# A change to a kernel

A Trainium2 kernel in raw Bass. Each change is traced through the code before it is run; then its result is given, and at the end why.

## The inputs

From the reference program:

~~~python
kernel_name = 'mk_adj_resnorm_d2_adj_r2_12ec9a'
~~~

The reference program's inputs, by name, type and shape:

~~~text
x: float32 [4096, 128]
adj: float32 [4096, 4096]
L0_gnn_gcn_w: float32 [128, 128]
L0_gnn_gcn_b: float32 [128]
L0_gnn_ln_g: float32 [128]
L0_gnn_ln_b: float32 [128]
L0_gnn_w_in: float32 [128, 512]
L0_gnn_conv_w: float32 [256, 4]
L0_gnn_conv_b: float32 [256]
L0_gnn_w_xp: float32 [256, 40]
L0_gnn_w_dt: float32 [8, 256]
L0_gnn_b_dt: float32 [256]
L0_gnn_A_log: float32 [256, 16]
L0_gnn_D_skip: float32 [256]
L0_gnn_w_out: float32 [256, 128]
L1_gnn_x2: float32 [4096, 128]
L1_gnn_eps1: float32 [1]
L1_gnn_eps2: float32 [1]
L1_gnn_W1: float32 [3, 128, 128]
L1_gnn_b1: float32 [3, 128]
L1_gnn_W2: float32 [3, 128, 128]
L1_gnn_b2: float32 [3, 128]
L1_gnn_Wm: float32 [128, 256]
L1_gnn_bm: float32 [128]
~~~

## The kernel

This version passes the check below. Parts that the changes do not touch are left out, as marked.

~~~python
import concourse.bass as bass
from concourse import mybir
from contextlib import ExitStack
F32 = mybir.dt.float32
ALU = mybir.AluOpType
ACT = mybir.ActivationFunctionType
P = 128
N = 4096
D = 128
T = 512
NC = N // T
JT = T // P
G = 2
Q = 32
S = 16
R = 8
KC = 4
HALO = KC - 1
L = 3
NBLK = N // T
RING = 4
SLOTS = 4
SLOTS_C = 3
AHEAD = 2
KEEP = 5
EPS = 1e-5
PIECES = 2
STAGES = 4
MOVES_0 = 2
WARM, WARM_W = 2, 256
LOG_EXP = "natural_log_exp_and_others"
ROW_B = 16
ROW_DT = (0, 64)
XP = 64
XP_ROWS = 16 + 2 * S
PACK = {}
_at = 0
for _n, _w in (("gcn_w", D), ("w_in", 4 * P), ("w_xp", G * (R + 2 * S)), ("w_out", G * D),
               ("W1", L * D), ("W2", L * D), ("Wm", 2 * D),
               ("ln_g", 1), ("ln_b", 1), ("conv_w", G * KC), ("conv_b", G),
               ("D_skip", G), ("A_log", G * S), ("b1", L), ("b2", L)):
    PACK[_n] = (_at, _at + _w)
    _at += _w
PACK_W = _at
def row(what, n, columns):
    return [(what, n, m) for m in columns]
ALL = range(NBLK)
ONE, X, X2, X1, DOUBLE = ("x", "x2"), ("x",), ("x2",), ("x1",), ("x2", "x1")
def mixed(*lists):
    return [b for q in range(max(len(p) for p in lists)) for p in lists for b in p[q:q + 1]]
RAMP = row(X, 0, ALL)
FILL_BLOCKS = row(X, 1, ALL)
FILL = {"gcn": 10, "in_x": 7, "x_proj": 3, "dt": 12}
CHUNK_BLOCKS = [
    [(("x2", "x"), 2, 0)] + row(ONE, 2, ALL[1:]) + row(ONE, 3, ALL[:2]),
    row(ONE, 3, ALL[2:]) + row(ONE, 4, ALL[:4]),
    row(ONE, 4, ALL[4:]) + row(X, 5, ALL) + row(X1, 2, (0, 1)) + row(X, 6, (0,)) + row(X1, 3, (0, 1)),
    row(X, 6, (1,)) + row(X1, 4, (0, 1)) + mixed(row(X, 6, ALL[2:]), row(X2, 0, ALL[3:])) + row(DOUBLE, 0, ALL[:3]),
    row(X, 7, (0,)) + row(DOUBLE, 1, (0, 1)) + mixed(row(X, 7, ALL[1:]), row(X2, 1, ALL[4:])) + row(DOUBLE, 1, (2, 3)),
    row(DOUBLE, 5, ALL[:4]) + row(X2, 5, (5, 6)) + row(DOUBLE, 5, (4,)) + row(X2, 5, (7,))
    + row(X1, 2, (2, 3, 4)) + row(X1, 4, (2, 3, 4)) + row(X1, 3, (2, 3, 4)),
    row(DOUBLE, 6, (0,)) + row(X1, 7, (0, 1)) + row(DOUBLE, 6, ALL[1:5]) + row(X2, 6, (6, 7)) + row(DOUBLE, 6, (5,))
    + row(X1, 0, (3, 4, 5)) + row(X1, 1, (4, 5)),
    row(X2, 7, (0, 1)) + row(DOUBLE, 7, ALL[2:6]) + row(X2, 7, (7,)) + row(DOUBLE, 7, (6,))
    + row(X1, 2, (5, 6)) + row(X1, 3, (5, 6)) + row(X1, 4, (5, 6)),
]
AFTER_BLOCKS = row(X1, 0, (6,)) + row(X1, 1, (6,)) + row(X1, 6, (6,)) + row(X1, 5, (5, 6))
TAIL_BLOCKS = [b for n in range(NC) for b in row(X1, n, (NC - 1,))]
X2_ROWS = (2, 3, 4, 0, 1, 5, 6, 7)
X1_FIRST = (0, 1, 5, 6)
SUMS = [("two", 2, (0, 1)), ("two", 3, (0, 1)),
        ("two", 4, (0, 1)), ("two", 0, (0, 1, 2)),
        ("two", 1, (0, 1)), ("two", 1, (2, 3)),
        ("x", 5, (0, 1, 2, 3, 4)), ("x", 2, (2, 3, 4)), ("two", 4, (2, 3, 4)), ("x", 3, (2, 3, 4)),
        ("two", 7, (0, 1)), ("x", 6, (0, 1, 2, 3, 4, 5)), ("two", 0, (3, 4, 5)), ("x", 1, (4, 5)),
        ("x", 7, (2, 3, 4, 5, 6)), ("two", 2, (5, 6)), ("x", 3, (5, 6)), ("two", 4, (5, 6)),
        ("x", 0, (6,)), ("x2", 1, (6,)), ("two", 6, (6,)), ("x", 5, (5, 6))]
SUMS += [(("x2", "x")[n % 2], n, (NC - 1,)) for n in range(NC)]
BANK = [bank for bank, _, _ in SUMS]
LOADS = RAMP + FILL_BLOCKS
FIRST = []
for _blocks in CHUNK_BLOCKS:
    FIRST.append(len(LOADS))
    LOADS = LOADS + _blocks
AFTER_AT = len(LOADS)
LOADS = LOADS + AFTER_BLOCKS
TAIL_AT = len(LOADS)
LOADS = LOADS + TAIL_BLOCKS
assert sorted((part, n, m) for what, n, m in LOADS for part in what) == sorted(
    (part, n, m) for part in ("x", "x1", "x2") for n in range(NC) for m in range(NBLK))
def chunk_blocks(c):
    return CHUNK_BLOCKS[c]
def block_steps(blk):
    return [(part, jt) for part in blk[0] for jt in range(JT)]
def blocks_with(part, n):
    return [i for i, blk in enumerate(LOADS) if part in blk[0] and blk[1] == n]
FIRST_OF = {(part, n): blocks_with(part, n)[0] for part in ("x", "x2") for n in range(NC)}
LAST_OF = {(part, n): blocks_with(part, n)[-1] for part in ("x", "x2") for n in range(NC)}
X2_DOUBLE = [n for n in X2_ROWS if LOADS[LAST_OF["x2", n]][0] == DOUBLE]
SUM_OF = {i: next(q for q, (_, n, ms) in enumerate(SUMS) if blk[1] == n and blk[2] in ms)
          for i, blk in enumerate(LOADS) if "x1" in blk[0]}
OPENS = [min(i for i in SUM_OF if SUM_OF[i] == q) for q in range(len(SUMS))]
CLOSES = [max(i for i in SUM_OF if SUM_OF[i] == q) for q in range(len(SUMS))]
assert CLOSES == sorted(CLOSES)
def sum_before(no):
    return max([q for q in range(no) if BANK[q] == BANK[no]], default=-1)
def origin(c):
    return 4
def mlps(c):
    if c == 0:
        return []
    if c < NC - 1:
        return [(c - 1, (25, 27, 29, 31))]
    return [(6, (6, 9, 12, 15)), (7, (22, 24, 26, 28))]
def chain_steps(c):
    table = {}
    def put(unit, half, name, n):
        table.setdefault((unit, half), []).append((name, n))
# ... lines 119 to 129 left out
COST = {"z": 2, "out": 2, "in_x": 2}
# ... lines 131 to 143 left out
    done, at, units = 0.0, 0, []
# ... lines 145 to 157 left out
BLOCKS = [spread_blocks(c) for c in range(NC)]
def unit_of(i, q):
    return next(((c, u) for c in range(NC) for u in range(S) for h in range(2)
                 for b, lo, hi in BLOCKS[c][u][h] if b == i and lo <= q < hi), None)
UNIT_OF = {i: unit_of(i, len(block_steps(LOADS[i])) - 1) for i in range(FIRST[0], FIRST[-1] + len(chunk_blocks(NC - 1)))}
def rows_complete(n, part):
    i = LAST_OF[part, n]
    return unit_of(i, block_steps(LOADS[i]).index((part, JT - 1)))
FIRST_SUM = [q for q, (_, n, _) in enumerate(SUMS) if all(SUMS[p][1] != n for p in range(q))]
def last_two(c, unit):
    return max([q for q, i in enumerate(CLOSES) if BANK[q] == "two" and i in UNIT_OF and UNIT_OF[i] < (c, unit)],
               default=-1)
def sums_here(c, unit):
    before = (c, unit - 1) if unit else (c - 1, S - 1)
    return [no for no, i in enumerate(CLOSES) if UNIT_OF.get(i) == before]
for _no, _i in enumerate(OPENS):
    if BANK[_no] == "two" and _i in UNIT_OF:
        _c, _u = unit_of(_i, block_steps(LOADS[_i]).index(("x1", 0)))
        assert UNIT_OF[CLOSES[_no]][0] == _c and (_c, _u) >= (_c, 1)
        assert _c == NC - 1 or UNIT_OF[CLOSES[_no]][1] < origin(_c) + 2 or _u > origin(_c) + 5
def two_layer_graph_kernel(nc, blocks, x_d, x2_d, pack_d, w_dt_d, eps1_d, eps2_d, bm_d, gb_d, rows_d, out_d):
    ctx = ExitStack()
    with ctx:
        def sb(name, shape, dt=F32):
            return ctx.enter_context(nc.sbuf_tensor(name, shape, dt))
        def pb(name, shape=(P, T)):
            return ctx.enter_context(nc.psum_tensor(name, list(shape), F32))
        def sem(name):
            return ctx.enter_context(nc.semaphore(name))
        x_s = sb("x_s", [P, N // P, D])
        x2_s = sb("x2_s", [P, N // P, D])
# ... lines 189 to 202 left out
        ax2 = sb("ax2", [P, 2, T])
# ... lines 204 to 208 left out
        x1 = sb("x1", [P, KEEP, JT, D])
# ... lines 210 to 216 left out
        A = sb("A", [P, G, S])
# ... lines 218 to 229 left out
        def w(name):
            return pack[:, PACK[name][0]:PACK[name][1]]
# ... lines 232 to 243 left out
        p_x2 = pb("p_x2")
# ... lines 245 to 250 left out
        bm_tiles = bm[:, :].rearrange("p (t n) -> p t n", t=1).to_broadcast([P, JT, D])
        def both(row):
            return row.rearrange("p (g t) -> p g t", g=1).to_broadcast([P, G, T])
        s_pack, s_wdt, s_consts_in = sem("s_pack"), sem("s_wdt"), sem("s_consts_in")
        s_xs = [sem(f"s_xs{i}") for i in range(NBLK)]
        s_x2s = [sem(f"s_x2s{i}") for i in range(NBLK)]
        s_zero, s_A, s_idle = sem("s_zero"), sem("s_A"), sem("s_idle")
        s_wx3, s_scales, s_one_row = (sem(n) for n in ("s_wx3", "s_scales", "s_one_row"))
        s_bxzp, s_win, s_bias = (sem(n) for n in ("s_bxzp", "s_win", "s_bias"))
        s_tile = [sem(f"s_tile{i}") for i in range(PIECES * JT)]
        s_blk = [sem(f"s_blk{i}") for i in range(RING)]
        s_blk_used = sem("s_blk_used")
        s_rows, s_dA = sem("s_rows"), sem("s_dA")
        s_spread = [sem(f"s_spread{i}") for i in range(SLOTS)]
        s_spread_C = [sem(f"s_spread_C{i}") for i in range(SLOTS_C)]
        s_bmul, s_scan, s_cmul = sem("s_bmul"), sem("s_scan"), sem("s_cmul")
        s_state, s_acc = sem("s_state"), sem("s_acc")
        s_px, s_px2, s_ax, s_ax2 = (sem(n) for n in ("s_px", "s_px2", "s_ax", "s_ax2"))
        s_sum_first, s_pick, s_row_0, s_h0, s_gcn, s_gb, s_relu, s_hst, s_hrs, s_norm, s_turn, s_h = (sem(n) for n in (
            "s_sum_first", "s_pick", "s_row_0", "s_h0", "s_gcn", "s_gb", "s_relu", "s_hst", "s_hrs", "s_norm", "s_turn", "s_h"))
        s_xc, s_halo, s_xcopy, s_xcv, s_tap, s_conv, s_u = (sem(n) for n in (
            "s_xc", "s_halo", "s_xcopy", "s_xcv", "s_tap", "s_conv", "s_u"))
        s_z, s_zcopy, s_gate = sem("s_z"), sem("s_zcopy"), sem("s_gate")
        s_dbcp, s_xpart, s_xsum, s_dbc = (sem(n) for n in ("s_dbcp", "s_xpart", "s_xsum", "s_dbc"))
        s_dtp, s_abs, s_sp, s_dtsum, s_dt, s_dtu, s_yinit = (sem(n) for n in (
            "s_dtp", "s_abs", "s_sp", "s_dtsum", "s_dt", "s_dtu", "s_yinit"))
        s_ysum, s_yg, s_o, s_r, s_stats, s_rv, s_shift, s_x1 = (sem(n) for n in (
            "s_ysum", "s_yg", "s_o", "s_r", "s_stats", "s_rv", "s_shift", "s_x1"))
        s_mm2, s_mr2, s_res0, s_res1, s_two_add = (sem(n) for n in ("s_mm2", "s_mr2", "s_res0", "s_res1", "s_two_add"))
        s_l, s_f, s_mg, s_fr, s_fst, s_fv, s_fin, s_fin_dve = (sem(n) for n in (
            "s_l", "s_f", "s_mg", "s_fr", "s_fst", "s_fv", "s_fin", "s_fin_dve"))
        s_out = [sem(f"s_out{i}") for i in range(STAGES)]
        def wait(eng, s, value):
            if value > 0:
                eng.wait_ge(s, value)
        def filled(i):
            return s_blk[i % RING], 16 * (i // RING + (i % RING >= PIECES))
        def sum_bank(no):
            return {"two": p_two, "x": p_x, "x2": p_x2}[BANK[no]]
        def stage(k):
            return dtu[:, k % STAGES // 2, k % 2, :].rearrange("p (t n) -> p t n", t=JT)
        def last_r(k):
            return prod[:, k % 4 // 2, k % 2, :].rearrange("p (t n) -> p t n", t=JT)
        def fcount(k, l):
            done = 0
            for t in range(NC + 5):
                for ll in (2, 1, 0):
                    kk = t - 1 - ll
                    if 0 <= kk < NC:
                        done += 1
                        if (kk, ll) == (k, l):
                            return done
            return 0
        def normalise(eng, k, tiles, part, s_done):
            if k >= STAGES:
                eng.wait_ge(s_out[k % STAGES], 16 * (k // STAGES))
            eng.wait_ge(s_fv, 2 * part + 2)
            for q in tiles:
                last = eng.tensor_scalar(stage(k)[:, q, :], last_r(k)[:, q, :], mv[:, k % 4, q, 0:1],
                                         rstd[:, k % 4, q:q + 1], ALU.subtract, ALU.mult)
            last.then_inc(s_done, 1)
        def end_parts(k):
            if not 0 <= k < NC:
                return []
            if k < NC - 1:
                return [(k, slice(0, JT))]
            return [(k, slice(0, JT // 2)), (k + 1, slice(JT // 2, JT))]
        def sums_of_y(i):
            return (S - 1) * (i // S) + min(i % S + 1, S - 1) if i >= 0 else 0
        pick = x1[0:XP_ROWS, 0, 0, :]
        def layer_bank(l):
            return (p_dA[0][:, :], p_dA[1][:, :], p_h[:, 0, :])[l]
        def merge_bank(part):
            return (p_h[:, 1, :], p_m[:, :])[part % 2].rearrange("p (t n) -> p t n", t=JT)
        block = ctx.enter_context(nc.Block())
        @block.sync
        def _(sp_):
            def load(i):
                _, n, m = LOADS[i]
                wait(sp_, s_blk_used, i - RING + 1)
                sp_.dma_start(ring[:, i % RING, :, :], blocks[n, m]).then_inc(s_blk[i % RING], 16)
            for i in range(PIECES):
                for jt in range(JT):
                    sp_.dma_start(ring[:, i, jt, :], blocks[0, i, :, jt]).then_inc(s_tile[JT * i + jt], 16)
            for k in range(PIECES, NBLK):
                load(k)
            for row in ROW_DT:
                sp_.dma_start(w_dt[row:row + R + 1, :], w_dt_d).then_inc(s_wdt, 16)
            sp_.dma_start(scale1[:, :], eps1_d).then_inc(s_consts_in, 16)
            sp_.dma_start(scale2[:, :], eps2_d).then_inc(s_consts_in, 16)
            sp_.dma_start(bm[:, :], bm_d).then_inc(s_consts_in, 16)
            sp_.dma_start(gb[:, :], gb_d).then_inc(s_consts_in, 16)
            for k in range(NBLK):
                load(NBLK + k)
                sp_.dma_start(x2_s[:, JT * k:JT * (k + 1), :], x2_d[k]).then_inc(s_x2s[k], 16)
            for i in range(2 * NBLK, len(LOADS)):
                load(i)
            for k in range(NC - 1):
                if k < NC - 2:
                    sp_.wait_ge(s_fin, k + 1)
                else:
                    sp_.wait_ge(s_fin_dve, 1)
                sp_.dma_start(out_d[k], stage(k)).then_inc(s_out[k % STAGES], 16)
            k = NC - 1
            for h, s_done, value in ((0, s_fin, NC - 1), (1, s_fin_dve, 2)):
                tiles = slice(h * JT // 2, (h + 1) * JT // 2)
                sp_.wait_ge(s_done, value)
                sp_.dma_start(out_d[k][:, tiles, :], stage(k)[:, tiles, :]).then_inc(s_out[k % STAGES], 16)
            for q in range(STAGES):
                sp_.wait_ge(s_out[q], 16 * (NC // STAGES + (q == k % STAGES)))
        @block.tensor
        def _(pe):
            def first(i, part, jt):
                _, n, m = LOADS[i]
                bank, tiles, s_taken, taken = ((p_x, x_s, s_ax, n) if part == "x" else
                                               (p_x2, x2_s, s_ax2, X2_ROWS.index(n)))
                opens = jt == 0 and i == FIRST_OF[part, n]
                closes = jt == JT - 1 and i == LAST_OF[part, n]
                if opens:
                    wait(pe, s_taken, taken)
                if part == "x2" and jt == 0 and i < FIRST[1]:
                    pe.wait_ge(s_x2s[m], 16)
                return pe.matmul(bank[:, :], tiles[:, JT * m + jt, :], ring[:, i % RING, jt, :],
                                 start=opens, stop=closes)
            def sum_taken(no):
                if no in FIRST_SUM:
                    pe.wait_ge(s_sum_first, FIRST_SUM.index(no) + 1)
                elif no >= 0:
                    pe.wait_ge(s_two_add, sum(1 for q in range(no + 1) if q not in FIRST_SUM))
            def second(i, jt, chunk, unit):
                _, n, m = LOADS[i]
                no = SUM_OF[i]
                opens = jt == 0 and i == OPENS[no]
# ... lines 384 to 386 left out
                if opens:
# ... lines 388 to 390 left out
                    elif BANK[no] == "x2":
                        pe.wait_ge(s_ax2, NC)
                    else:
                        pe.wait_ge(s_zcopy, G * (chunk + 1))
                        if unit > origin(chunk) and chunk + 1 < NC:
                            pe.wait_ge(s_dtu, G * (chunk + 1) + 1)
                return pe.matmul(sum_bank(no)[:, :], x1[:, m % KEEP, jt, :], ring[:, i % RING, jt, :],
                                 start=opens, stop=closes)
            def block_part(i, lo, hi, chunk=NC - 1, unit=S):
                steps = block_steps(LOADS[i])
                if lo == 0 and i >= PIECES:
                    pe.wait_ge(*filled(i))
                for q in range(lo, hi):
                    part, jt = steps[q]
                    last = second(i, jt, chunk, unit) if part == "x1" else first(i, part, jt)
                    if q == len(steps) - 1:
                        last.then_inc(s_blk_used, 1)
                    elif part in ("x", "x2") and jt == JT - 1 and i == LAST_OF[part, LOADS[i][1]]:
                        last.then_inc(s_px if part == "x" else s_px2, 1)
            def adjacency(c, unit, half):
                for i, lo, hi in BLOCKS[c][unit][half]:
                    block_part(i, lo, hi, c, unit)
            def step(name, n):
                if name == "gcn":
# ... lines 415 to 419 left out
                    for t in range(JT):
                        last = pe.matmul(p_m4[:, t, :], ax[:, n % 2, P * t:P * (t + 1)], gcn_w, start=True, stop=True)
                    last.then_inc(s_gcn, 1)
                elif name == "in_x":
                    pe.wait_ge(s_h, n + 1)
                    if n == 0:
                        pe.wait_ge(s_h0, 1)
                        pe.wait_ge(s_win, 1)
                    pe.matmul(p_m[:, :], w_in[:, 0:P], hr[:, :], start=True, stop=True).then_inc(s_xc, 1)
# ... lines 429 to 461 left out
                elif name == "mlp0":
                    pe.wait_ge(s_ax2, n + 1)
                    if n < 6:
                        pe.wait_ge(s_dtu, G * (n + 3))
                    elif n == 6:
                        pe.wait_ge(s_r, NC - 1)
                    else:
                        pe.wait_ge(s_res0, n)
                    pe.matmul(p_m[:, :], W2[:, 0, :], ax2[:, n % 2, :], start=True, stop=True).then_inc(s_mm2, 1)
                elif name in ("mlp1", "mlp2"):
                    l = int(name[3])
                    pe.wait_ge(s_mr2, L * n + l)
                    pe.matmul(p_m[:, :], W2[:, l, :], mb[:, (l - 1) % 2, :], start=True, stop=True).then_inc(s_mm2, 1)
                elif name == "mlp3":
                    pe.wait_ge(s_mr2, L * n + L)
                    for t in range(JT):
                        last = pe.matmul(p_m4[:, t, :], mb[:, 0, P * t:P * (t + 1)], Wm[:, 1, :],
                                         start=True, stop=True)
                    last.then_inc(s_mm2, 1)
            pe.wait_ge(s_idle, 1)
            for _ in range(WARM):
                pe.matmul(p_m[:, 0:WARM_W], sq[:, 0:P], sq[:, 0:WARM_W], start=True, stop=True)
            for k in range(NBLK):
                if k:
                    pe.wait_ge(s_xs[k], 16)
                if k < PIECES:
                    for jt in range(JT):
                        pe.wait_ge(s_tile[JT * k + jt], 32 if k == 0 and jt < 2 else 16)
                        block_part(k, jt, jt + 1)
                else:
                    block_part(k, 0, JT)
            pe.wait_ge(s_pack, 16)
            for q in range(2 * G):
                last = pe.matmul(p_h[:, 1, q:q + 1], w_in[:, P * q:P * (q + 1)], w("ln_b"), start=True, stop=True)
            last.then_inc(s_bxzp, 1)
            pe.wait_ge(s_wx3, 1)
            pe.wait_ge(s_wdt, 32)
            tile = 0
            for name in ("gcn", "in_x", "x_proj", "dt"):
                step(name, 0)
                if name == "dt":
                    pe.wait_ge(s_pick, 2)
                    pe.matmul(p_h[:, 0, :], pick, dbc[0:XP_ROWS, :], start=True, stop=True).then_inc(s_row_0, 1)
                for _ in range(FILL.get(name, 0)):
                    block_part(NBLK + tile // JT, tile % JT, tile % JT + 1)
# ... lines 507 to 543 left out
        def _(act):
            def decay(c, unit):
                i = S * c + unit
                if unit == 0:
                    act.wait_ge(s_dt, G * (c + 1))
                for g in range(G):
                    wait(act, s_scan, G * (i - 1) + g + 1)
                    act.activation(p_dA[g][:, :], dt_[:, c % 2, g, :], ACT.Exp,
                                   scale=A[:, g, unit:unit + 1]).then_inc(s_dA, 1)
            def spread_row(i):
                c, unit = i // S, i % S
                if unit == 0 or i == 1:
                    act.wait_ge(s_rows, 16 * (c + 1))
                wait(act, s_bmul, i - SLOTS + 1)
                q = (i - 1) % SLOTS
                act.dma_start(spread[:, q, :],
                              rows_d[c % 2, unit:unit + 1, :].to_broadcast([P, T])).then_inc(s_spread[q], 16)
            def spread_row_C(i):
                c, unit = i // S, i % S
                if unit == 0:
                    act.wait_ge(s_rows, 16 * (c + 1))
                wait(act, s_cmul, i - SLOTS_C + 1)
                act.dma_start(spread_C[:, i % SLOTS_C, :], rows_d[c % 2, S + unit:S + unit + 1, :].to_broadcast([P, T])
                              ).then_inc(s_spread_C[i % SLOTS_C], 16)
            def take_x(n):
                if LOADS[LAST_OF["x", n]][0] == ONE:
                    act.wait_ge(s_px, n - 1)
                else:
                    act.wait_ge(s_blk_used, LAST_OF["x", n] + 1)
                wait(act, s_gcn, n - 1)
                act.activation(ax[:, n % 2, :], p_x[:, :], ACT.Copy).then_inc(s_ax, 1)
            def take_x2(n):
                q = X2_ROWS.index(n)
                if LOADS[LAST_OF["x2", n]][0][-1] == "x2":
                    act.wait_ge(s_blk_used, LAST_OF["x2", n] + 1)
                else:
                    act.wait_ge(s_px2, 1 + X2_DOUBLE.index(n))
                wait(act, s_mm2, 4 * (q - 2) + 1)
                act.activation(ax2[:, q % 2, :], p_x2[:, :], ACT.Copy).then_inc(s_ax2, 1)
            def step(name, n):
                b = n % 2
                if name == "norm":
                    act.wait_ge(s_hst, 2 * n + 2)
                    act.activation(rstd[:, 2 + b, :], mv[:, 2 + b, :, 1], ACT.Ln, bias=eps_t[:, :]).then_inc(s_hrs, 1)
                    act.wait_ge(s_hrs, 4 * n + 1)
                    act.activation(rstd[:, 2 + b, :], rstd[:, 2 + b, :], ACT.Exp, scale=-0.5).then_inc(s_hrs, 1)
                    act.wait_ge(s_hrs, 4 * n + 2)
                    act.activation(nrstd_h[:, :], rstd[:, 2 + b, :], ACT.Copy, scale=-1.0).then_inc(s_hrs, 1)
                    act.wait_ge(s_hrs, 4 * n + 3)
                    for t in range(JT):
                        last = act.activation(shift_h[:, t:t + 1], mv[:, 2 + b, t, 0:1], ACT.Copy,
# ... lines 595 to 665 left out
                elif name == "x1":
# ... lines 667 to 678 left out
                    if n >= KEEP:
                        act.wait_ge(s_blk_used, max(i for i in SUM_OF if LOADS[i][2] == n - KEEP) + 1)
                        act.wait_ge(s_res1, n - KEEP + 1)
                    for t in range(JT):
                        last = act.activation(x1[:, n % KEEP, t, :], r4[:, t, :], ACT.Identity,
                                              bias=shift[:, t:t + 1], scale=rstd[:, b, t:t + 1])
                    last.then_inc(s_x1, 1)
                elif name in ("mlp0", "mlp1", "mlp2"):
                    l = int(name[3])
                    act.wait_ge(s_mm2, 4 * n + l + 1)
                    act.activation(mb[:, l % 2, :], p_m[:, :], ACT.Relu, bias=b2[:, l:l + 1],
                                   scale=scale2[:, :] if l == 0 else 1.0).then_inc(s_mr2, 1)
            def steps_of(c):
                table = {}
                def put(unit, name, n):
                    table.setdefault(unit, []).append((name, n))
# ... lines 695 to 705 left out
                    put(o - 1, "norm", c + 1)
                    put(o, "moves", c + 1)
                    put(o + 2, "in_x", c + 1)
                    put(o + 3, "silu", c + 1)
                    put(o + 3, "silu_gate", c)
                    put(o + 3, "log_exp", c)
                    put(o + 4, "x_part", c + 1)
                    put(o + 5, "rows", c + 1)
                    put(o + 6, "softplus", c + 1)
                    put(o + 7, "dt_copy", c + 1)
                    put(o + 7, "y_init", c + 1)
                return table
            act.dma_start(x_s[:, 0, :], x_d[0, :, 0]).then_inc(s_tile[0], 16)
            act.dma_start(x_s[:, 1:JT, :], x_d[0, :, 1:JT]).then_inc(s_tile[1], 16)
            for k in range(1, NBLK):
                if k == 2:
                    act.wait_ge(s_tile[1], 32)
                elif k in (3, 4):
                    act.wait_ge(s_tile[3 * k - 7], 16)
                elif k > 4:
                    act.wait_ge(*filled(k - 3))
                act.dma_start(x_s[:, JT * k:JT * (k + 1), :], x_d[k]).then_inc(s_xs[k], 16)
            act.dma_start(pack[:, :], pack_d).then_inc(s_pack, 16)
            act.preload_act_table_set(LOG_EXP)
            act.wait_ge(s_pack, 16)
            act.activation(A[:, :, :], w("A_log").rearrange("p (g s) -> p g s", g=G), ACT.Exp).then_inc(s_A, 1)
            act.wait_ge(s_A, 1)
            act.activation(A[:, :, :], A[:, :, :], ACT.Copy, scale=-1.0).then_inc(s_A, 1)
            take_x(0)
            for name in ("norm", "moves", "in_x", "silu", "log_exp", "x_part", "rows", "softplus", "dt_copy", "y_init"):
                step(name, 0)
                if name == "norm":
                    act.wait_ge(s_scales, 1)
                if name == "softplus":
                    for i in range(1, AHEAD + 1):
# ... lines 741 to 747 left out
            for c in range(NC):
                table = steps_of(c)
                for unit in range(S):
# ... lines 751 to 760 left out
                        take_x(1)
                    for no in sums_here(c, unit):
                        if no in FIRST_SUM:
                            n = SUMS[no][1]
                            act.wait_ge(s_blk_used, CLOSES[no] + 1)
                            act.activation(acc2[:, T * n:T * (n + 1)], sum_bank(no)[:, :],
                                           ACT.Copy).then_inc(s_sum_first, 1)
                    for name, n in table.get(unit, ()):
                        step(name, n)
                    for n in range(NC):
                        if n >= 2 and rows_complete(n, "x") == (c, unit):
                            take_x(n)
                        if rows_complete(n, "x2") == (c, unit):
                            take_x2(n)
            step("x1", NC - 1)
            for t in range(NC + 5):
                for l, dst in ((2, sq[:, :]), (1, ax[:, 1, :]), (0, hr[:, :])):
                    k = t - 1 - l
                    if 0 <= k < NC:
                        act.wait_ge(s_l, fcount(k, l))
                        if l == 2:
                            wait(act, s_mg, k)
                        act.activation(dst, layer_bank(l), ACT.Relu, bias=b1[:, l:l + 1],
                                       scale=scale1[:, :] if l == 0 else 1.0).then_inc(s_f, 1)
                k = t - 4
                for part, tiles in end_parts(k):
                    b = k % 4
                    act.wait_ge(s_fst, 2 * part + 2)
                    act.activation(rstd[:, b, tiles], mv[:, b, tiles, 1], ACT.Ln, bias=eps_t[:, :]).then_inc(s_fv, 1)
                    act.wait_ge(s_fv, 2 * part + 1)
                    act.activation(rstd[:, b, tiles], rstd[:, b, tiles], ACT.Exp, scale=-0.5).then_inc(s_fv, 1)
        @block.vector
        def _(dve):
            def scans(c, unit):
                i = S * c + unit
                dve.wait_ge(s_bmul, i + 1)
                wait(dve, s_cmul, i)
                if unit == 0:
                    wait(dve, s_ysum, c)
                wait(dve, s_state, min(i, S * (NC - 1)))
                for g in range(G):
                    dve.wait_ge(s_dA, G * i + g + 1)
                    first = 0.0 if c == 0 else state[:, unit, g:g + 1]
                    dve.tensor_tensor_scan(p_h[:, g, :], p_dA[g][:, :], bh[:, i % 3, g, :], first,
                                           ALU.mult, ALU.add).then_inc(s_scan, 1)
            def times_C(c, unit):
                i = S * c + unit
# ... lines 808 to 823 left out
                if c < NC - 1:
                    dve.tensor_tensor(y[:, b, :, :], p_h[:, :, :], y[:, b, :, :], ALU.add).then_inc(s_ysum, 1)
                    return
                dve.tensor_tensor(p_h[:, :, :], p_h[:, :, :], y[:, b, :, :], ALU.add).then_inc(s_ysum, 1)
                dve.wait_ge(s_ysum, c + 1)
                dve.wait_ge(s_gate, c + 1)
                dve.tensor_tensor(y[:, b, :, :], p_h[:, :, :], gate[:, :, :], ALU.mult).then_inc(s_yg, 1)
            def taps(n, g):
                bank = (p_m, p_two)[g]
                dve.wait_ge(s_xcv, G * n + g + 1)
                for k in range(KC - 1):
                    if k:
                        dve.wait_ge(s_tap, (KC - 2) * (G * n + g) + k)
                    dve.scalar_tensor_tensor(out=bank[:, :], in0=xcv[:, g, k:k + T], scalar=conv_w[:, g, k:k + 1],
                                             in1=bank[:, :], op0=ALU.mult, op1=ALU.add
                                             ).then_inc(s_tap if k < KC - 2 else s_conv, 1)
            def add_sum(no):
                if no in FIRST_SUM:
                    return
                n = SUMS[no][1]
                dve.wait_ge(s_sum_first, 1 + next(q for q, first in enumerate(FIRST_SUM) if SUMS[first][1] == n))
                dve.wait_ge(s_blk_used, CLOSES[no] + 1)
                dve.tensor_tensor(acc2[:, T * n:T * (n + 1)], sum_bank(no)[:, :], acc2[:, T * n:T * (n + 1)],
                                  ALU.add).then_inc(s_two_add, 1)
            def statistics(src, s_st, n):
                for t in range(JT):
                    last = dve.bn_stats(bn6[:, t, :], src[:, t, :])
                last.then_inc(s_st, 1)
                dve.wait_ge(s_st, 2 * n + 1)
            def aggregate(s_st, b):
                for t in range(JT):
                    last = dve.bn_aggr(mv[:, b, t, :], bn6[:, t, :])
                return last
            def step(name, n):
                b = n % 2
                if name == "stats":
                    dve.wait_ge(s_gcn, n + 1)
                    dve.scalar_tensor_tensor(out=p_m4, in0=gb_tiles, scalar=-1.0, in1=p_m4,
                                             op0=ALU.mult, op1=ALU.max).then_inc(s_gb, 1)
                    dve.wait_ge(s_gb, n + 1)
                    dve.tensor_tensor(sq4, p_m4, gb_tiles, ALU.add).then_inc(s_relu, 1)
                    dve.wait_ge(s_relu, n + 1)
                    for t in range(JT):
                        last = dve.bn_stats(bn6[:, t, :], sq4[:, t, :])
                    last.then_inc(s_hst, 1)
                    dve.wait_ge(s_hst, 2 * n + 1)
                    for t in range(JT):
                        last = dve.bn_aggr(mv[:, 2 + b, t, :], bn6[:, t, :])
                    last.then_inc(s_hst, 1)
                elif name == "turn":
                    dve.wait_ge(s_norm, n + 1)
                    wait(dve, s_h, n)
                    dve.transpose(turned[:, :, :].rearrange("p t n -> p (t n)"), sq[:, :]).then_inc(s_turn, 1)
                elif name == "moves":
                    dve.wait_ge(s_turn, n + 1)
                    for q in range(MOVES_0, P // Q):
                        for r in range(P // Q):
                            last = dve.tensor_copy(hr4[Q * r:Q * (r + 1), :, Q * q:Q * (q + 1)],
                                                   turned[Q * q:Q * (q + 1), :, Q * r:Q * (r + 1)])
                    last.then_inc(s_h0, 1)
                elif name in ("taps0", "taps1"):
                    taps(n, int(name[4]))
                elif name == "x_sum":
# ... lines 887 to 892 left out
                    dve.scalar_tensor_tensor(out=dbc[0:XP_ROWS, :], in0=p_m[0:XP_ROWS, :], scalar=one_row[0:XP_ROWS, :],
                                             in1=sq[0:XP_ROWS, :], op0=ALU.add, op1=ALU.add).then_inc(s_xsum, 1)
                elif name == "dt_sum":
                    dve.wait_ge(s_sp, n + 1)
                    for g, bank in ((1, p_two), (0, p_m)):
                        dve.scalar_tensor_tensor(out=bank[:, :], in0=bank[:, :], scalar=0.0, in1=dt_[:, b, g, :],
                                                 op0=ALU.max, op1=ALU.add).then_inc(s_dtsum, 1)
                elif name == "dtu":
                    dve.wait_ge(s_u, G * (n + 1))
                    for q, (g, bank) in enumerate(((1, p_two), (0, p_m))):
                        dve.wait_ge(s_dt, G * n + q + 1)
                        dve.tensor_tensor(dtu[:, b, g, :], bank[:, :], u[:, g, :], ALU.mult).then_inc(s_dtu, 1)
                elif name == "out":
                    dve.wait_ge(s_o, n + 1)
                    wait(dve, s_dtp, G * min(n + 1, NC))
                    dve.tensor_tensor(r4, p_m4, x_s[:, JT * n:JT * (n + 1), :], ALU.add).then_inc(s_r, 1)
                    dve.wait_ge(s_r, n + 1)
                    statistics(r4, s_stats, n)
                    aggregate(s_stats, b).then_inc(s_stats, 1)
                elif name == "mlp3":
                    rows = X2_ROWS[n]
                    tiles = resid[:, JT * rows:JT * (rows + 1), :]
                    dve.wait_ge(s_mm2, 4 * n + 4)
                    if rows in X1_FIRST:
                        dve.wait_ge(s_res1, rows + 1)
                        dve.tensor_tensor(tiles, p_m4, tiles, ALU.add).then_inc(s_res0, 1)
                    else:
                        dve.tensor_tensor(tiles, p_m4, bm_tiles, ALU.add).then_inc(s_res0, 1)
            def steps_of(c):
                table = {}
                def put(unit, place, name, n):
                    table.setdefault((unit, place), []).append((name, n))
                if c:
                    put(2, 0, "out", c - 1)
                for q, halves in mlps(c):
                    unit = halves[L] // 2
                    put(min(unit + 1, S - 1), int(unit == S - 1), "mlp3", q)
                if c + 1 < NC:
                    o = origin(c)
                    put(o - 1, 0, "stats", c + 1)
                    put(o, 0, "turn", c + 1)
                    put(o + 3, 0, "taps0", c + 1)
                    put(o + 3, 1, "taps1", c + 1)
                    put(o + 5, 0, "x_sum", c + 1)
                    put(o + 7, 0, "dt_sum", c + 1)
                    put(o + 7, 1, "dtu", c + 1)
                return table
            dve.memset(sq[:, :], 0.0).then_inc(s_idle, 1)
            dve.memset(eps_t[:, :], EPS)
            dve.wait_ge(s_pack, 16)
            dve.wait_ge(s_bxzp, 1)
            dve.tensor_scalar(w_in, w_in, w("ln_g"), None, ALU.mult).then_inc(s_win, 1)
            dve.tensor_copy(b_xz[:, :], p_h[:, 1, 0:2 * G]).then_inc(s_bias, 1)
            dve.wait_ge(s_bias, 1)
            for g in range(G):
                last = dve.scalar_tensor_tensor(out=b_cv[:, g:g + 1], in0=b_xz[:, g:g + 1],
                                                scalar=conv_w[:, g, HALO:KC], in1=conv_b[:, g:g + 1],
                                                op0=ALU.mult, op1=ALU.add)
            last.then_inc(s_bias, 1)
            dve.wait_ge(s_consts_in, 64)
            dve.tensor_scalar(scale1[:, :], scale1[:, :], 1.0, 1.0, ALU.add, ALU.add)
            dve.tensor_scalar(scale2[:, :], scale2[:, :], 1.0, 1.0, ALU.add, ALU.add).then_inc(s_scales, 1)
            for name in ("stats", "turn", "moves", "taps0", "taps1", "x_sum", "dt_sum", "dtu"):
                step(name, 0)
            dve.wait_ge(s_row_0, 1)
            dve.wait_ge(s_dtu, G)
            for g in range(G):
# ... lines 960 to 980 left out
            tiles = resid[:, JT * (NC - 1):JT * NC, :]
            dve.tensor_tensor(tiles, tiles, x1[:, (NC - 1) % KEEP, :, :], ALU.add).then_inc(s_res1, 1)
            for t in range(NC + 4):
                if t < NC:
                    add_sum(SUM_OF[TAIL_AT + t])
                k = t - 4
                for part, tiles in end_parts(k):
                    wait(dve, s_fin, k - 3)
                    dve.wait_ge(s_res1, NC if k == NC - 1 else k + 1)
                    dve.wait_ge(s_mg, part + 1)
                    dve.tensor_tensor(last_r(k)[:, tiles, :], merge_bank(part)[:, tiles, :],
                                      resid[:, JT * k:JT * (k + 1), :][:, tiles, :], ALU.add).then_inc(s_fr, 1)
                    dve.wait_ge(s_fr, part + 1)
                    for q in range(JT)[tiles]:
# ... lines 995 to 1003 left out
        def _(pool):
            def times_B(i):
                c, unit = i // S, i % S
                if unit == 0:
                    pool.wait_ge(s_dtu, G * (c + 1))
                wait(pool, s_scan, G * (i - 2))
                q = (i - 1) % SLOTS
                pool.wait_ge(s_spread[q], 16 * ((i - 1) // SLOTS + 1))
                pool.tensor_tensor(bh[:, i % 3, :, :], both(spread[:, q, :]), dtu[:, c % 2, :, :],
                                   ALU.mult).then_inc(s_bmul, 1)
            def add_product(i):
                c, unit = i // S, i % S
                if unit == 0:
                    pool.wait_ge(s_yinit, G * (c + 1))
                pool.wait_ge(s_cmul, i + 1)
                wait(pool, s_acc, sums_of_y(i - 1))
                pool.tensor_tensor(y[:, c % 2, :, :], y[:, c % 2, :, :], prod[:, i % 2, :, :],
                                   ALU.add).then_inc(s_acc, 1)
            def step(name, n):
                if name == "gate_y":
                    pool.wait_ge(s_ysum, n + 1)
                    pool.wait_ge(s_gate, n + 1)
                    pool.tensor_tensor(y[:, n % 2, :, :], y[:, n % 2, :, :], gate[:, :, :], ALU.mult).then_inc(s_yg, 1)
                elif name == "resid":
                    pool.wait_ge(s_x1, n + 1)
                    tiles = resid[:, JT * n:JT * (n + 1), :]
                    if n in X1_FIRST:
                        pool.wait_ge(s_consts_in, 64)
                        pool.tensor_tensor(tiles, bm_tiles, x1[:, n % KEEP, :, :], ALU.add).then_inc(s_res1, 1)
                    else:
                        pool.wait_ge(s_res0, X2_ROWS.index(n) + 1)
                        pool.tensor_tensor(tiles, tiles, x1[:, n % KEEP, :, :], ALU.add).then_inc(s_res1, 1)
            pool.memset(xcv[:, :, 0:HALO], 0.0)
            pool.memset(one_row[:, :], 0.0)
# ... lines 1038 to 1066 left out
def kernel(**inputs):
# ... lines 1068 to 1071 left out
    def rows(m):
        m = m.reshape(m.shape[0], -1)
        return m.reshape(-1, P, m.shape[1]).transpose(1, 0, 2).reshape(P, -1)
# ... lines 1075 to 1082 left out
    x, x2 = (a[n].reshape(NC, JT, P, D).transpose(0, 2, 1, 3) for n in ("x", "x2"))
# ... lines 1084 to 1092 left out
    d = {k: nc.dram_tensor(k, v.shape, F32, kind="ExternalInput").ap() for k, v in arrays.items()}
    out = nc.dram_tensor("out_tiles", (NC, P, JT, D), F32, kind="ExternalOutput").ap()
    def spread(ap):
        return ap.rearrange("(a n) -> a n", a=1).to_broadcast([P, ap.shape[0]])
    rows_d = nc.dram_tensor("bc_rows", (2, 2 * S, T), F32, kind="Internal").ap()
# ... lines 1098 to 1103 left out
~~~

## The check

Each version is built for the chip and then run in the instruction-level simulator with its race detector on. The run must end, and the outputs must be finite and agree with the reference within bounds. A version can fail by a data race, a semaphore race, a deadlock, NaN or inf, wrong values, a read of memory that it has not written, or a refusal by the build. The simulator fills memory that was never written with NaN and refuses most reads of bytes that still belong to an earlier tile.

## Change 1, to the kernel above

~~~diff
--- before.py
+++ after.py
@@ -24,7 +24,8 @@
 AHEAD = 2
 KEEP = 5
 EPS = 1e-5
-PIECES = 2
+PIECES = 1
+BOTH = 2
 STAGES = 4
 MOVES_0 = 2
 WARM, WARM_W = 2, 256
@@ -48,17 +49,18 @@
 ONE, X, X2, X1, DOUBLE = ("x", "x2"), ("x",), ("x2",), ("x1",), ("x2", "x1")
 def mixed(*lists):
     return [b for q in range(max(len(p) for p in lists)) for p in lists for b in p[q:q + 1]]
-RAMP = row(X, 0, ALL)
+RAMP = row(ONE, 0, ALL[:BOTH]) + row(X, 0, ALL[BOTH:])
 FILL_BLOCKS = row(X, 1, ALL)
 FILL = {"gcn": 10, "in_x": 7, "x_proj": 3, "dt": 12}
 CHUNK_BLOCKS = [
     [(("x2", "x"), 2, 0)] + row(ONE, 2, ALL[1:]) + row(ONE, 3, ALL[:2]),
     row(ONE, 3, ALL[2:]) + row(ONE, 4, ALL[:4]),
     row(ONE, 4, ALL[4:]) + row(X, 5, ALL) + row(X1, 2, (0, 1)) + row(X, 6, (0,)) + row(X1, 3, (0, 1)),
-    row(X, 6, (1,)) + row(X1, 4, (0, 1)) + mixed(row(X, 6, ALL[2:]), row(X2, 0, ALL[3:])) + row(DOUBLE, 0, ALL[:3]),
+    row(X, 6, (1,)) + row(X1, 4, (0, 1)) + mixed(row(X, 6, ALL[2:]), row(X2, 0, ALL[3:])) + row(DOUBLE, 0, (2,))
+    + row(X1, 0, (0, 1)),
     row(X, 7, (0,)) + row(DOUBLE, 1, (0, 1)) + mixed(row(X, 7, ALL[1:]), row(X2, 1, ALL[4:])) + row(DOUBLE, 1, (2, 3)),
-    row(DOUBLE, 5, ALL[:4]) + row(X2, 5, (5, 6)) + row(DOUBLE, 5, (4,)) + row(X2, 5, (7,))
-    + row(X1, 2, (2, 3, 4)) + row(X1, 4, (2, 3, 4)) + row(X1, 3, (2, 3, 4)),
+    row(DOUBLE, 5, ALL[:5]) + row(X2, 5, (5,)) + row(X1, 2, (2, 3, 4)) + row(X2, 5, (6, 7))
+    + row(X1, 3, (2, 3, 4)) + row(X1, 4, (2, 3, 4)),
     row(DOUBLE, 6, (0,)) + row(X1, 7, (0, 1)) + row(DOUBLE, 6, ALL[1:5]) + row(X2, 6, (6, 7)) + row(DOUBLE, 6, (5,))
     + row(X1, 0, (3, 4, 5)) + row(X1, 1, (4, 5)),
     row(X2, 7, (0, 1)) + row(DOUBLE, 7, ALL[2:6]) + row(X2, 7, (7,)) + row(DOUBLE, 7, (6,))
@@ -71,7 +73,7 @@
 SUMS = [("two", 2, (0, 1)), ("two", 3, (0, 1)),
         ("two", 4, (0, 1)), ("two", 0, (0, 1, 2)),
         ("two", 1, (0, 1)), ("two", 1, (2, 3)),
-        ("x", 5, (0, 1, 2, 3, 4)), ("x", 2, (2, 3, 4)), ("two", 4, (2, 3, 4)), ("x", 3, (2, 3, 4)),
+        ("x", 5, (0, 1, 2, 3, 4)), ("x", 2, (2, 3, 4)), ("x", 3, (2, 3, 4)), ("two", 4, (2, 3, 4)),
         ("two", 7, (0, 1)), ("x", 6, (0, 1, 2, 3, 4, 5)), ("two", 0, (3, 4, 5)), ("x", 1, (4, 5)),
         ("x", 7, (2, 3, 4, 5, 6)), ("two", 2, (5, 6)), ("x", 3, (5, 6)), ("two", 4, (5, 6)),
         ("x", 0, (6,)), ("x2", 1, (6,)), ("two", 6, (6,)), ("x", 5, (5, 6))]
@@ -94,7 +96,8 @@
     return [(part, jt) for part in blk[0] for jt in range(JT)]
 def blocks_with(part, n):
     return [i for i, blk in enumerate(LOADS) if part in blk[0] and blk[1] == n]
-FIRST_OF = {(part, n): blocks_with(part, n)[0] for part in ("x", "x2") for n in range(NC)}
+FIRST_OF = {(part, n): blocks_with(part, n)[BOTH if (part, n) == ("x2", 0) else 0]
+            for part in ("x", "x2") for n in range(NC)}
 LAST_OF = {(part, n): blocks_with(part, n)[-1] for part in ("x", "x2") for n in range(NC)}
 X2_DOUBLE = [n for n in X2_ROWS if LOADS[LAST_OF["x2", n]][0] == DOUBLE]
 SUM_OF = {i: next(q for q, (_, n, ms) in enumerate(SUMS) if blk[1] == n and blk[2] in ms)
@@ -266,8 +269,8 @@
         s_bmul, s_scan, s_cmul = sem("s_bmul"), sem("s_scan"), sem("s_cmul")
         s_state, s_acc = sem("s_state"), sem("s_acc")
         s_px, s_px2, s_ax, s_ax2 = (sem(n) for n in ("s_px", "s_px2", "s_ax", "s_ax2"))
-        s_sum_first, s_pick, s_row_0, s_h0, s_gcn, s_gb, s_relu, s_hst, s_hrs, s_norm, s_turn, s_h = (sem(n) for n in (
-            "s_sum_first", "s_pick", "s_row_0", "s_h0", "s_gcn", "s_gb", "s_relu", "s_hst", "s_hrs", "s_norm", "s_turn", "s_h"))
+        s_sum_first, s_kept, s_pick, s_row_0, s_h0, s_gcn, s_gb, s_relu, s_hst, s_hrs, s_norm, s_turn, s_h = (sem(n) for n in (
+            "s_sum_first", "s_kept", "s_pick", "s_row_0", "s_h0", "s_gcn", "s_gb", "s_relu", "s_hst", "s_hrs", "s_norm", "s_turn", "s_h"))
         s_xc, s_halo, s_xcopy, s_xcv, s_tap, s_conv, s_u = (sem(n) for n in (
             "s_xc", "s_halo", "s_xcopy", "s_xcv", "s_tap", "s_conv", "s_u"))
         s_z, s_zcopy, s_gate = sem("s_z"), sem("s_zcopy"), sem("s_gate")
@@ -318,6 +321,7 @@
         def sums_of_y(i):
             return (S - 1) * (i // S) + min(i % S + 1, S - 1) if i >= 0 else 0
         pick = x1[0:XP_ROWS, 0, 0, :]
+        kept = x1[:, KEEP - 1, :, :].rearrange("p t n -> p (t n)")
         def layer_bank(l):
             return (p_dA[0][:, :], p_dA[1][:, :], p_h[:, 0, :])[l]
         def merge_bank(part):
@@ -342,6 +346,8 @@
             sp_.dma_start(gb[:, :], gb_d).then_inc(s_consts_in, 16)
             for k in range(NBLK):
                 load(NBLK + k)
+                if k < BOTH:
+                    continue
                 sp_.dma_start(x2_s[:, JT * k:JT * (k + 1), :], x2_d[k]).then_inc(s_x2s[k], 16)
             for i in range(2 * NBLK, len(LOADS)):
                 load(i)
@@ -368,7 +374,11 @@
                 closes = jt == JT - 1 and i == LAST_OF[part, n]
                 if opens:
                     wait(pe, s_taken, taken)
-                if part == "x2" and jt == 0 and i < FIRST[1]:
+                    if part == "x2" and taken == 0:
+                        pe.wait_ge(s_kept, 1)
+                if part == "x2" and i < BOTH:
+                    opens, closes = (i, jt) == (0, 0), (i, jt) == (BOTH - 1, JT - 1)
+                if part == "x2" and jt == 0 and PIECES <= i < FIRST[1] and m:
                     pe.wait_ge(s_x2s[m], 16)
                 return pe.matmul(bank[:, :], tiles[:, JT * m + jt, :], ring[:, i % RING, jt, :],
                                  start=opens, stop=closes)
@@ -481,15 +491,13 @@
             pe.wait_ge(s_idle, 1)
             for _ in range(WARM):
                 pe.matmul(p_m[:, 0:WARM_W], sq[:, 0:P], sq[:, 0:WARM_W], start=True, stop=True)
-            for k in range(NBLK):
-                if k:
-                    pe.wait_ge(s_xs[k], 16)
-                if k < PIECES:
-                    for jt in range(JT):
-                        pe.wait_ge(s_tile[JT * k + jt], 32 if k == 0 and jt < 2 else 16)
-                        block_part(k, jt, jt + 1)
-                else:
-                    block_part(k, 0, JT)
+            for jt in range(JT):
+                pe.wait_ge(s_tile[jt], 48 if jt < 2 else 16)
+                block_part(0, jt, jt + 1)
+                block_part(0, JT + jt, JT + jt + 1)
+            for k in range(1, NBLK):
+                pe.wait_ge(s_xs[k], 16)
+                block_part(k, 0, len(block_steps(LOADS[k])))
             pe.wait_ge(s_pack, 16)
             for q in range(2 * G):
                 last = pe.matmul(p_h[:, 1, q:q + 1], w_in[:, P * q:P * (q + 1)], w("ln_b"), start=True, stop=True)
@@ -715,16 +723,17 @@
                     put(o + 7, "dt_copy", c + 1)
                     put(o + 7, "y_init", c + 1)
                 return table
-            act.dma_start(x_s[:, 0, :], x_d[0, :, 0]).then_inc(s_tile[0], 16)
-            act.dma_start(x_s[:, 1:JT, :], x_d[0, :, 1:JT]).then_inc(s_tile[1], 16)
+            for jt, tiles in ((0, slice(0, 1)), (1, slice(1, JT))):
+                act.dma_start(x_s[:, tiles, :], x_d[0, :, tiles]).then_inc(s_tile[jt], 16)
+                act.dma_start(x2_s[:, tiles, :], x2_d[0, :, tiles]).then_inc(s_tile[jt], 16)
             for k in range(1, NBLK):
-                if k == 2:
-                    act.wait_ge(s_tile[1], 32)
-                elif k in (3, 4):
-                    act.wait_ge(s_tile[3 * k - 7], 16)
-                elif k > 4:
+                if k in (2, 3):
+                    act.wait_ge(s_tile[2 * k - 3], 48 if k == 2 else 16)
+                elif k > 3:
                     act.wait_ge(*filled(k - 3))
                 act.dma_start(x_s[:, JT * k:JT * (k + 1), :], x_d[k]).then_inc(s_xs[k], 16)
+                if k < BOTH:
+                    act.dma_start(x2_s[:, JT * k:JT * (k + 1), :], x2_d[k]).then_inc(s_x2s[k], 16)
             act.dma_start(pack[:, :], pack_d).then_inc(s_pack, 16)
             act.preload_act_table_set(LOG_EXP)
             act.wait_ge(s_pack, 16)
@@ -770,7 +779,7 @@
                     for n in range(NC):
                         if n >= 2 and rows_complete(n, "x") == (c, unit):
                             take_x(n)
-                        if rows_complete(n, "x2") == (c, unit):
+                        if n and rows_complete(n, "x2") == (c, unit):
                             take_x2(n)
             step("x1", NC - 1)
             for t in range(NC + 5):
@@ -909,6 +918,11 @@
                     dve.wait_ge(s_r, n + 1)
                     statistics(r4, s_stats, n)
                     aggregate(s_stats, b).then_inc(s_stats, 1)
+                elif name == "rows_0":
+                    q = X2_ROWS.index(0)
+                    dve.wait_ge(s_px2, 1 + X2_DOUBLE.index(0))
+                    dve.wait_ge(s_mm2, 4 * (q - 2) + 1)
+                    dve.tensor_tensor(ax2[:, q % 2, :], p_x2[:, :], kept, ALU.add).then_inc(s_ax2, 1)
                 elif name == "mlp3":
                     rows = X2_ROWS[n]
                     tiles = resid[:, JT * rows:JT * (rows + 1), :]
@@ -927,6 +941,9 @@
                 for q, halves in mlps(c):
                     unit = halves[L] // 2
                     put(min(unit + 1, S - 1), int(unit == S - 1), "mlp3", q)
+                done = rows_complete(0, "x2")
+                if c == done[0]:
+                    put(done[1] + 1, 0, "rows_0", 0)
                 if c + 1 < NC:
                     o = origin(c)
                     put(o - 1, 0, "stats", c + 1)
@@ -939,6 +956,8 @@
                 return table
             dve.memset(sq[:, :], 0.0).then_inc(s_idle, 1)
             dve.memset(eps_t[:, :], EPS)
+            dve.wait_ge(s_blk_used, BOTH)
+            dve.tensor_copy(kept, p_x2[:, :]).then_inc(s_kept, 1)
             dve.wait_ge(s_pack, 16)
             dve.wait_ge(s_bxzp, 1)
             dve.tensor_scalar(w_in, w_in, w("ln_g"), None, ALU.mult).then_inc(s_win, 1)
~~~

### Trace

1. Hunks in order.
   - `PIECES` becomes 1 and `BOTH = 2` is new. This reaches the `s_tile` count and `filled`.
   - `RAMP`: row 0 blocks 0 and 1 become `ONE`. Chunk 3 keeps `DOUBLE` only for (0,2), then `X1` (0,0), (0,1). Chunk 5 is reordered, and two `SUMS` entries swap.
   - `FIRST_OF["x2", 0]` takes entry 2.
   - New semaphore `s_kept`; new view `kept` = `x1` slot 4.
   - Sync skips `x2_s` loads 0 and 1.
   - PE: `first` gets new start/stop flags and waits; the ramp loop is rewritten.
   - ACT: it loads those `x2_s` pieces, gets new throttling waits, and no longer takes x2 row 0.
   - DVE: new early copy into `kept`, and new step `rows_0`.

2. Coverage assert.
   - x2 row 0 is blocks 0,1 (ramp), 3..7 (`X2`), 2 (`DOUBLE`): eight, each once.
   - x1 row 0 is 2, then 0,1 here, with 3,4,5 and 6,7 elsewhere.
   - Row 5 x2 is 0..4, 5, 6, 7. x1 rows 2, 3, 4 each keep (2,3,4).
   - Chunk 5 closes sums in the order x-5, x-2, x-3, two-4, which is the new `SUMS` order, so `CLOSES == sorted(CLOSES)` holds there. In chunk 3, sum two-0 opens at (0,2) and closes at (0,1), after two-4.

3. Ring and first tiles.
   - Sync fills slot 0 in four pieces into `s_tile[0..3]`, and blocks 1.. go through `load`.
   - `filled(1)` = 16*(0+1) = 16. `filled(4)` is slot 0, 16*(1+0) = 16, and the first `s_blk[0]` increment is indeed block 4's. `filled(5)` = 32. Correct.
   - `s_tile[0]` receives ring, x and x2 tile 0: 48. `s_tile[1]` receives ring, x 1..3 and x2 1..3: 48. `s_tile[2]` and `s_tile[3]` get 16.
   - PE waits 48, 48, 16, 16. Every wait asks for the full total; the Trainium skill's page on DMA warns that when several transfers in flight share a semaphore, a smaller count can be met before a given one has landed.
   - ACT k=2 waits `s_tile[1]` for 48, k=3 waits `s_tile[3]` for 16, and k=4 waits `filled(1)`. The highest index is 3, inside the four semaphores.

4. Who supplies `x2_s`?
   - Group 0 comes from ACT, covered by `s_tile`; group 1 from ACT under `s_x2s[1]`; groups 2..7 from sync.
   - Nothing increments `s_x2s[0]`, so would a wait on it hang? The condition ends `and m`, so m=0 never waits. PE has already waited for the tiles at the ramp.
   - Block 1 has `PIECES <= 1` and m=1, so it waits `s_x2s[1]`.

5. Ramp accumulation.
   - Block 0's steps are x 0..3, then x2 0..3. The loop calls steps jt and 4+jt alternately, so step 7 runs last and increments `s_blk_used`.
   - The x matmuls start at (0,0) in `p_x`. The x2 matmuls start at (0,0) and stop at (1,3) in `p_x2`. The banks differ, so neither start clears the other's bits.
   - For x2 in the ramp, `opens` is first computed against `FIRST_OF` (entry 2, the `X2` block (0,3)), so the taken wait is skipped and then the flags are replaced.
   - `LAST_OF["x",0]` is still block 7, kind `X`, so `take_x(0)` waits for 8 used blocks and no stray `s_px` appears.

6. The early DVE copy.
   - `dve.wait_ge(s_blk_used, BOTH)` means block 1's last step, the final x2 matmul, has completed; PE matmuls complete in order.
   - PE's next use of `p_x2` is row 2, whose `taken` is 0, and it then waits `s_kept` >= 1. So no bank collision and no lost partial sum.
   - Could the wait hang DVE's start-up? PE's ramp needs `s_idle`, already issued before it, and DMAs that DVE does not gate. No cycle.

7. Is `kept` intact until read?
   - `pick` uses slot 0. Slot 4 is written by ACT step "x1" with n=4, whose guard `n >= KEEP` does not cover `kept`.
   - That step follows the "out" step for n=4, which DVE runs in chunk 5 (`put(2, 0, "out", c - 1)`). `rows_0` runs in chunk 3, earlier in the DVE queue.
   - The lines of ACT's x1 holding its statistics wait are left out. However, its visible inputs `r4` and the statistics come from DVE's out step, and earlier ACT work in chunk 4 depends on later DVE results such as `s_scan`. `decay` waits `s_scan` of later units, so ACT passes only after `rows_0` in the in-order queue.

8. `rows_0` itself.
   - `X2_DOUBLE` in row order is [0,1,6,7]: row 5 ends in `X2` 7, as before. It waits `s_px2` >= 1, incremented at ("x2",3) of block (0,2), which is not that block's last step.
   - Is the DVE write of `kept` ordered with its DVE read? The Trainium skill warns that the DRAIN alone does not make this safe. PE waited `s_kept` before row 2 and later raised `s_px2`, so the chain goes through PE.
   - q=3, so it writes `ax2[:,1]` after `s_mm2` >= 5, the mlp0 of q=1 run in chunk 2. The earlier reader is done.
   - Operands: one PSUM input, one SBUF input, SBUF output, 128 by 512 each. Legal.

9. `s_ax2` now has two incrementing engines. Can a wait be met by the wrong one?
   - Counts 1..3 are ACT's rows 2,3,4. PE opens row 0 only at 3. DVE needs row 0 finished, giving 4.
   - PE opens row 1 at 4 before ACT can take row 1. The increments form one chain. ACT's `if n and` drops row 0, so the total stays 8.

10. Does `rows_0` have a unit to run in?
    - It is put at `done[1] + 1`; a value of 16 would never run.
    - Chunk 3 has 14 four-step blocks before the `DOUBLE`, so x2 completes at step 60 of 72, with 12 steps following. `spread_blocks` is left out; an even spread gives about unit 13, so unit 14. Thirteen matmuls in the last unit would be needed to break it.

11. Chunk 5 banks.
    - Sum x-5 closes at step 40 of 88 and x-2 opens at 44; the old gap was also four steps, later in the chunk.
    - PE may wait for ACT's copy, issued one unit later. A cycle would need ACT to await a PE chain step placed behind that wait. `chain_steps` is left out, so this cannot be settled.
    - The x-2 to x-3 gap is eight steps. Two-4 now opens at step 76, past `origin + 5`, which suits the printed assert.

12. Forecast. No printed line fails. The riskiest new access is the `kept` read in `rows_0`, closed by PE's `s_kept` wait ahead of `s_px2`. The remaining doubt is a hang over the earlier x-5/x-2 handover in chunk 5 or the unseen unit placement. A pass is expected.

Verdict before the run: it passes the check (chance of passing: 77 in 100).

### Result

The version passed the check.

## Why change 1 passed

A near version deadlocked:

~~~text
DeadlockException: Deadlock detected!
simulate(): machine quiescent with 46 timeline(s) still parked — deadlock:
  core 0 I-104: parked on SemWait { wait: SyncWait { sync_type: semaphore, id: 136, ant_name: Some("s_blk_used"), wait_mode: sem_ge_imm, wait_value: Some(17), wait_reg: None }, receive_overhead_ns: 0 }
  core 0 I-2019: parked on SemWait { wait: SyncWait { sync_type: semaphore, id: 175, ant_name: Some("s_z"), wait_mode: sem_ge_imm, wait_value: Some(1), wait_reg: None }, receive_overhead_ns: 8 }
[cut]
~~~

From that version to this one:

~~~diff
--- before.py
+++ after.py
@@ -379,5 +379,5 @@
                 if part == "x2" and i < BOTH:
                     opens, closes = (i, jt) == (0, 0), (i, jt) == (BOTH - 1, JT - 1)
-                if part == "x2" and jt == 0 and PIECES <= i < FIRST[1]:
+                if part == "x2" and jt == 0 and PIECES <= i < FIRST[1] and m:
                     pe.wait_ge(s_x2s[m], 16)
                 return pe.matmul(bank[:, :], tiles[:, JT * m + jt, :], ring[:, i % RING, jt, :],
~~~

The easiest place to break was PE's first chunk block. `RAMP` and `FILL_BLOCKS` hold 8 blocks each, so this is block 16, `(("x2", "x"), 2, 0)`, with `m` = 0. Sync now skips `x2_s` groups 0 and 1. ACT loads group 0 under `s_tile[0]` and `s_tile[1]`, and its `s_x2s[k]` increments begin at k = 1. Nothing increments `s_x2s[0]`.

The near version's condition, `PIECES <= i < FIRST[1]`, still made PE wait for `s_x2s[0]` to reach 16 at that block. The message fits: `load(20)` waits for `s_blk_used` at 20 - 4 + 1 = 17, and only blocks 0 to 15 were used. I-104 is likely that sync wait. The parked `s_z` wait is likely for a PE step queued behind the stuck matmul. PE's own line is cut from the message.

`and m` removes that wait, and the same wait at block 24, `(ONE, 3, 0)`, which also has `m` = 0 and lies before `FIRST[1]`. The data stays ordered because the ramp waits for 48 on `s_tile[0]` and `s_tile[1]`, and each counts a ring piece, an x piece and an x2 piece. The deciding rule comes from the code: a semaphore that nothing increments never meets a positive wait. The partial row 0 sum survives through `s_kept`, which PE awaits before row 2 restarts `p_x2`.

On a chip. No chip run of this version is shown, and a pass in the simulator leaves that open.

The trace in hindsight. Step 4 decided it: it asked whether a wait on `s_x2s[0]` would hang and closed that with `and m`, exactly the line in which the near version differs. Its closing step named the `kept` read as riskiest instead, a risk closed soundly by steps 6 and 8.

Step 10 rested on a guess about `spread_blocks`, and step 11 left `chain_steps` open. The pass settles both in the simulator: `rows_0` had a unit to run in, and the handover from x-5 to x-2 in chunk 5 did not hang. Step 7 worked around the left-out lines of ACT's "x1" step, and no race was reported there.

To carry over. When a load moves to another queue and another semaphore, list every remaining wait on the old semaphore index and check that something still increments it, and that the replacement wait covers the same bytes before the first read.
